# FFN block local attention: the ScalarE copies of turned probabilities and of attention output move from the end of a step to its start, with batch and drain loops adjusted

A Trainium2 kernel in raw Bass, reviewed for correctness before it was run.

## The reference

~~~python
import numpy as np
import jax
import jax.numpy as jnp
def _softmax(x, axis=-1):
    return jax.nn.softmax(x, axis=axis)
def _gelu(x):
    return jax.nn.gelu(x, approximate=True)
def _silu(x):
    return jax.nn.silu(x)
def _sigmoid(x):
    return jax.nn.sigmoid(x)
def _layernorm(x, axis=-1, eps=1e-05):
    m = jnp.mean(x, axis=axis, keepdims=True)
    v = jnp.var(x, axis=axis, keepdims=True)
    return (x - m) / jnp.sqrt(v + eps)
def _scatter_add(tgt, idx, src, axis=0):
    return tgt.at[idx].add(src)
def _segment_sum(src, seg, n):
    return jax.ops.segment_sum(src, seg, n)
kernel_name = 'mk_seq_postln_d1_jaxref_r8_9f8425'
def setup_inputs(seed: int=0):
    np.random.seed(seed)
    _w = jnp.asarray
    def _L0_attn_setup():
        import jax, jax.numpy as jnp
        import numpy as np
        H, KV, D = (8, 2, 32)
        RD = D // 4
        ROPE_THETA = 10000.0
        def _rope_cos_sin(seq_len, dtype):
            inv_freq = 1.0 / ROPE_THETA ** (jnp.arange(0, RD, 2, dtype=jnp.float32) / RD)
            pos = jnp.arange(seq_len, dtype=jnp.float32)
            freqs = pos[:, None] * inv_freq[None, :]
            emb = jnp.concatenate([freqs, freqs], axis=-1)
            return (jnp.cos(emb).astype(dtype), jnp.sin(emb).astype(dtype))
        def _apply_partial_rope(x, cos, sin):
            x_rot, x_pass = (x[..., :RD], x[..., RD:])
            half = RD // 2
            rot = jnp.concatenate([-x_rot[..., half:], x_rot[..., :half]], axis=-1)
            x_rot = x_rot * cos[None, None] + rot * sin[None, None]
            return jnp.concatenate([x_rot, x_pass], axis=-1)
        key = jax.random.key(seed)
        ks = jax.random.split(key, 5)
        B, S, hid = (4, 256, 128)
        s = 0.02
        return {'hidden_states': jax.random.normal(ks[0], (B, S, hid), jnp.float32), 'Wq': jax.random.normal(ks[1], (hid, H * D * 2), jnp.float32) * s, 'Wk': jax.random.normal(ks[2], (hid, KV * D), jnp.float32) * s, 'Wv': jax.random.normal(ks[3], (hid, KV * D), jnp.float32) * s, 'Wo': jax.random.normal(ks[4], (H * D, hid), jnp.float32) * s}
    _L0_attn_in = _L0_attn_setup()
    def _L0_ffn_setup():
        import jax, jax.numpy as jnp
        import numpy as np
        DIM = 128
        DEPTH = 2
        HEADS = 8
        DIM_HEAD = 64
        WINDOW = 64
        INNER = HEADS * DIM_HEAD
        HID = int(DIM * 4 * 2 / 3)
        B, N = (2, 1024)
        QK_SCALE = 8.0
        def shift_token(t):
            t1, t2 = jnp.split(t, 2, axis=-1)
            t2 = jnp.pad(t2, ((0, 0), (1, 0), (0, 0)))[:, :-1]
            return jnp.concatenate([t1, t2], axis=-1)
        def l2norm(t):
            return t / jnp.clip(jnp.linalg.norm(t, axis=-1, keepdims=True), 1e-12)
        def rotate_half(x):
            x1, x2 = jnp.split(x, 2, axis=-1)
            return jnp.concatenate([-x2, x1], axis=-1)
        def rotary_xpos(q, k):
            n = q.shape[-2]
            half_idx = jnp.arange(0, DIM_HEAD, 2, dtype=jnp.float32)
            inv_freq = 1.0 / 10000.0 ** (half_idx / DIM_HEAD)
            t = jnp.arange(n, dtype=jnp.float32)
            freqs = t[:, None] * inv_freq[None, :]
            freqs = jnp.concatenate([freqs, freqs], axis=-1)
            base = (half_idx + 0.4 * DIM_HEAD) / (1.4 * DIM_HEAD)
            power = (t - n // 2) / float(WINDOW // 2)
            scale = base[None, :] ** power[:, None]
            scale = jnp.concatenate([scale, scale], axis=-1)
            cos, sin = (jnp.cos(freqs), jnp.sin(freqs))
            q = q * cos * scale + rotate_half(q) * sin * scale
            k = k * cos / scale + rotate_half(k) * sin / scale
            return (q, k)
        def local_attention(q, k, v):
            b, h, n, d = q.shape
            w = n // WINDOW
            bq = q.reshape(b, h, w, WINDOW, d) * QK_SCALE
            bk = k.reshape(b, h, w, WINDOW, d)
            bv = v.reshape(b, h, w, WINDOW, d)
            def look_around(t):
                p = jnp.pad(t, ((0, 0), (0, 0), (1, 0), (0, 0), (0, 0)))
                return jnp.concatenate([p[:, :, :w], p[:, :, 1:]], axis=3)
            bk, bv = (look_around(bk), look_around(bv))
            bt = jnp.arange(n).reshape(w, WINDOW)
            btp = jnp.pad(bt, ((1, 0), (0, 0)), constant_values=-1)
            btk = jnp.concatenate([btp[:w], btp[1:]], axis=1)
            sim = jnp.einsum('bhwid,bhwjd->bhwij', bq, bk)
            i = bt[:, :, None]
            j = btk[:, None, :]
            mask = (i < j) | (i > j + WINDOW) | (j == -1)
            sim = jnp.where(mask, -jnp.finfo(sim.dtype).max, sim)
            attn = jax.nn.softmax(sim, axis=-1)
            out = jnp.einsum('bhwij,bhwjd->bhwid', attn, bv)
            return out.reshape(b, h, n, d)
        def _layer(x, wqkv, qs, ksc, wo, lg, lb, w1, b1, w2, b2):
            b, n, _ = x.shape
            h = shift_token(x)
            qkv = h @ wqkv
            q, k, v = jnp.split(qkv, 3, axis=-1)
            to_heads = lambda t: t.reshape(b, n, HEADS, DIM_HEAD).transpose(0, 2, 1, 3)
            q, k, v = (to_heads(q), to_heads(k), to_heads(v))
            q = l2norm(q) * qs
            k = l2norm(k) * ksc
            q, k = rotary_xpos(q, k)
            o = local_attention(q, k, v)
            o = o.transpose(0, 2, 1, 3).reshape(b, n, INNER)
            x = x + o @ wo
            h = shift_token(x)
            mu = h.mean(-1, keepdims=True)
            var = h.var(-1, keepdims=True)
            h = (h - mu) / jnp.sqrt(var + 1e-05) * lg + lb
            h = h @ w1 + b1
            a, g = jnp.split(h, 2, axis=-1)
            h = a * jax.nn.gelu(g, approximate=False)
            x = x + h @ w2 + b2
            return x
        key = jax.random.key(seed)
        ks = jax.random.split(key, 6)
        return {'x': jax.random.normal(ks[0], (B, N, DIM), jnp.float32), 'wqkv': jax.random.normal(ks[1], (DEPTH, DIM, 3 * INNER), jnp.float32) * 0.02, 'q_scale': jnp.ones((DEPTH, DIM_HEAD), jnp.float32), 'k_scale': jnp.ones((DEPTH, DIM_HEAD), jnp.float32), 'wo': jax.random.normal(ks[2], (DEPTH, INNER, DIM), jnp.float32) * 0.02, 'ln_g': jnp.ones((DEPTH, DIM), jnp.float32), 'ln_b': jnp.zeros((DEPTH, DIM), jnp.float32), 'w1': jax.random.normal(ks[3], (DEPTH, DIM, 2 * HID), jnp.float32) * 0.02, 'b1': jnp.zeros((DEPTH, 2 * HID), jnp.float32), 'w2': jax.random.normal(ks[4], (DEPTH, HID, DIM), jnp.float32) * 0.02, 'b2': jnp.zeros((DEPTH, DIM), jnp.float32)}
    _L0_ffn_in = _L0_ffn_setup()
    _d = {'L0_attn_hidden_states': _L0_attn_in['hidden_states'], 'L0_attn_Wq': _L0_attn_in['Wq'], 'L0_attn_Wk': _L0_attn_in['Wk'], 'L0_attn_Wv': _L0_attn_in['Wv'], 'L0_attn_Wo': _L0_attn_in['Wo'], 'L0_ffn_wqkv': _L0_ffn_in['wqkv'], 'L0_ffn_q_scale': _L0_ffn_in['q_scale'], 'L0_ffn_k_scale': _L0_ffn_in['k_scale'], 'L0_ffn_wo': _L0_ffn_in['wo'], 'L0_ffn_ln_g': _L0_ffn_in['ln_g'], 'L0_ffn_ln_b': _L0_ffn_in['ln_b'], 'L0_ffn_w1': _L0_ffn_in['w1'], 'L0_ffn_b1': _L0_ffn_in['b1'], 'L0_ffn_w2': _L0_ffn_in['w2'], 'L0_ffn_b2': _L0_ffn_in['b2']}
    _x0 = _d['L0_attn_hidden_states']
    _d['L0_attn_hidden_states'] = jax.random.normal(jax.random.fold_in(jax.random.key(seed), 1), (8, 512, 128), dtype=_x0.dtype)
    del _x0
    return _d
def reference(L0_attn_hidden_states, L0_attn_Wq, L0_attn_Wk, L0_attn_Wv, L0_attn_Wo, L0_ffn_wqkv, L0_ffn_q_scale, L0_ffn_k_scale, L0_ffn_wo, L0_ffn_ln_g, L0_ffn_ln_b, L0_ffn_w1, L0_ffn_b1, L0_ffn_w2, L0_ffn_b2):
    def _L0_attn_ref(hidden_states, Wq, Wk, Wv, Wo):
        import jax, jax.numpy as jnp
        import numpy as np
        H, KV, D = (8, 2, 32)
        RD = D // 4
        ROPE_THETA = 10000.0
        def _rope_cos_sin(seq_len, dtype):
            inv_freq = 1.0 / ROPE_THETA ** (jnp.arange(0, RD, 2, dtype=jnp.float32) / RD)
            pos = jnp.arange(seq_len, dtype=jnp.float32)
            freqs = pos[:, None] * inv_freq[None, :]
            emb = jnp.concatenate([freqs, freqs], axis=-1)
            return (jnp.cos(emb).astype(dtype), jnp.sin(emb).astype(dtype))
        def _apply_partial_rope(x, cos, sin):
            x_rot, x_pass = (x[..., :RD], x[..., RD:])
            half = RD // 2
            rot = jnp.concatenate([-x_rot[..., half:], x_rot[..., :half]], axis=-1)
            x_rot = x_rot * cos[None, None] + rot * sin[None, None]
            return jnp.concatenate([x_rot, x_pass], axis=-1)
        B, S, _ = hidden_states.shape
        G = H // KV
        qg = hidden_states @ Wq
        q, gate = (qg[..., :H * D], qg[..., H * D:])
        k = hidden_states @ Wk
        v = hidden_states @ Wv
        q = q.reshape(B, S, H, D).transpose(0, 2, 1, 3)
        k = k.reshape(B, S, KV, D).transpose(0, 2, 1, 3)
        v = v.reshape(B, S, KV, D).transpose(0, 2, 1, 3)
        cos, sin = _rope_cos_sin(S, q.dtype)
        q = _apply_partial_rope(q, cos, sin)
        k = _apply_partial_rope(k, cos, sin)
        qg4 = q.reshape(B, KV, G, S, D)
        scores = jnp.einsum('bkgsd,bktd->bkgst', qg4, k) / jnp.sqrt(jnp.asarray(D, q.dtype))
        attn = jax.nn.softmax(scores, axis=-1)
        out = jnp.einsum('bkgst,bktd->bkgsd', attn, v)
        out = out.reshape(B, H, S, D).transpose(0, 2, 1, 3).reshape(B, S, H * D)
        out = out * jax.nn.silu(gate)
        return out @ Wo
    def _L0_ffn_ref(x, wqkv, q_scale, k_scale, wo, ln_g, ln_b, w1, b1, w2, b2):
        import jax, jax.numpy as jnp
        import numpy as np
        DIM = 128
        DEPTH = 2
        HEADS = 8
        DIM_HEAD = 64
        WINDOW = 64
        INNER = HEADS * DIM_HEAD
        HID = int(DIM * 4 * 2 / 3)
        B, N = (2, 1024)
        QK_SCALE = 8.0
        def shift_token(t):
            t1, t2 = jnp.split(t, 2, axis=-1)
            t2 = jnp.pad(t2, ((0, 0), (1, 0), (0, 0)))[:, :-1]
            return jnp.concatenate([t1, t2], axis=-1)
        def l2norm(t):
            return t / jnp.clip(jnp.linalg.norm(t, axis=-1, keepdims=True), 1e-12)
        def rotate_half(x):
            x1, x2 = jnp.split(x, 2, axis=-1)
            return jnp.concatenate([-x2, x1], axis=-1)
        def rotary_xpos(q, k):
            n = q.shape[-2]
            half_idx = jnp.arange(0, DIM_HEAD, 2, dtype=jnp.float32)
            inv_freq = 1.0 / 10000.0 ** (half_idx / DIM_HEAD)
            t = jnp.arange(n, dtype=jnp.float32)
            freqs = t[:, None] * inv_freq[None, :]
            freqs = jnp.concatenate([freqs, freqs], axis=-1)
            base = (half_idx + 0.4 * DIM_HEAD) / (1.4 * DIM_HEAD)
            power = (t - n // 2) / float(WINDOW // 2)
            scale = base[None, :] ** power[:, None]
            scale = jnp.concatenate([scale, scale], axis=-1)
            cos, sin = (jnp.cos(freqs), jnp.sin(freqs))
            q = q * cos * scale + rotate_half(q) * sin * scale
            k = k * cos / scale + rotate_half(k) * sin / scale
            return (q, k)
        def local_attention(q, k, v):
            b, h, n, d = q.shape
            w = n // WINDOW
            bq = q.reshape(b, h, w, WINDOW, d) * QK_SCALE
            bk = k.reshape(b, h, w, WINDOW, d)
            bv = v.reshape(b, h, w, WINDOW, d)
            def look_around(t):
                p = jnp.pad(t, ((0, 0), (0, 0), (1, 0), (0, 0), (0, 0)))
                return jnp.concatenate([p[:, :, :w], p[:, :, 1:]], axis=3)
            bk, bv = (look_around(bk), look_around(bv))
            bt = jnp.arange(n).reshape(w, WINDOW)
            btp = jnp.pad(bt, ((1, 0), (0, 0)), constant_values=-1)
            btk = jnp.concatenate([btp[:w], btp[1:]], axis=1)
            sim = jnp.einsum('bhwid,bhwjd->bhwij', bq, bk)
            i = bt[:, :, None]
            j = btk[:, None, :]
            mask = (i < j) | (i > j + WINDOW) | (j == -1)
            sim = jnp.where(mask, -jnp.finfo(sim.dtype).max, sim)
            attn = jax.nn.softmax(sim, axis=-1)
            out = jnp.einsum('bhwij,bhwjd->bhwid', attn, bv)
            return out.reshape(b, h, n, d)
        def _layer(x, wqkv, qs, ksc, wo, lg, lb, w1, b1, w2, b2):
            b, n, _ = x.shape
            h = shift_token(x)
            qkv = h @ wqkv
            q, k, v = jnp.split(qkv, 3, axis=-1)
            to_heads = lambda t: t.reshape(b, n, HEADS, DIM_HEAD).transpose(0, 2, 1, 3)
            q, k, v = (to_heads(q), to_heads(k), to_heads(v))
            q = l2norm(q) * qs
            k = l2norm(k) * ksc
            q, k = rotary_xpos(q, k)
            o = local_attention(q, k, v)
            o = o.transpose(0, 2, 1, 3).reshape(b, n, INNER)
            x = x + o @ wo
            h = shift_token(x)
            mu = h.mean(-1, keepdims=True)
            var = h.var(-1, keepdims=True)
            h = (h - mu) / jnp.sqrt(var + 1e-05) * lg + lb
            h = h @ w1 + b1
            a, g = jnp.split(h, 2, axis=-1)
            h = a * jax.nn.gelu(g, approximate=False)
            x = x + h @ w2 + b2
            return x
        for l in range(DEPTH):
            x = _layer(x, wqkv[l], q_scale[l], k_scale[l], wo[l], ln_g[l], ln_b[l], w1[l], b1[l], w2[l], b2[l])
        return x
    x = L0_attn_hidden_states
    x = _layernorm(x + _L0_attn_ref(x, L0_attn_Wq, L0_attn_Wk, L0_attn_Wv, L0_attn_Wo), axis=-1)
    x = _layernorm(x + _L0_ffn_ref(x, L0_ffn_wqkv, L0_ffn_q_scale, L0_ffn_k_scale, L0_ffn_wo, L0_ffn_ln_g, L0_ffn_ln_b, L0_ffn_w1, L0_ffn_b1, L0_ffn_w2, L0_ffn_b2), axis=-1)
    return x
_drawn_inputs = setup_inputs
def setup_inputs(seed=0):
    import zlib
    import numpy as np
    out = dict(_drawn_inputs(seed))
    spreads = {'L0_ffn_q_scale': (1.0, 0.6),
     'L0_ffn_k_scale': (1.0, 0.6),
     'L0_ffn_ln_g': (1.0, 0.6),
     'L0_ffn_ln_b': (0.0, 0.8),
     'L0_ffn_b1': (0.0, 0.8),
     'L0_ffn_b2': (0.0, 0.422)}
    factors = {'L0_attn_Wq': 8.0,
     'L0_attn_Wk': 8.0,
     'L0_attn_Wv': 8.0,
     'L0_attn_Wo': 8.0,
     'L0_ffn_wqkv': 3.78,
     'L0_ffn_wo': 3.773,
     'L0_ffn_w1': 6.213,
     'L0_ffn_w2': 6.124}
    for name, (base, spread) in spreads.items():
        noise = np.random.default_rng([zlib.crc32(name.encode()), seed]).standard_normal(out[name].shape)
        drawn = base * np.exp(spread * noise) if base else spread * noise
        out[name] = jnp.asarray(drawn.astype(out[name].dtype))
    for name, factor in factors.items():
        out[name] = (out[name] * factor).astype(out[name].dtype)
    return out
~~~

## The kernel before

This version passed the check below.

Parts that the change does not touch are left out, as marked.

~~~python
from contextlib import ExitStack
import concourse.bass as bass
from concourse import mybir
ALU = mybir.AluOpType
ACT = mybir.ActivationFunctionType
F32 = mybir.dt.float32
F32R = mybir.dt.float32r
BF16 = mybir.dt.bfloat16
I32 = mybir.dt.int32
AX_X = mybir.AxisListType.X
P = 128
B, S, C = 8, 512, 128
TT = S // P
LN_EPS = 1e-5
H, KV, D = 8, 2, 32
G = H // KV
NQK = (H + KV) * D
NQKV = NQK + KV * D
RD = D // 4
SPLIT = 3 * D
SM_SCALE = float(D) ** -0.5
LAYERS, LH, LD, W = 2, 8, 64, 64
INNER = LH * LD
PAIRS = LH // 2
KW = W + P
QK_SCALE = 8.0
MASKED = -1e38
HID = 341
HT = (HID + P - 1) // P
HSIZE = [min(P, HID - P * i) for i in range(HT)]
B1A, B1G, LNG, LNB, B2, NCOLS = 0, HT, 2 * HT, 2 * HT + 1, 2 * HT + 2, 2 * HT + 3
XW = S + 2
# ... lines 33 to 59 left out
NEWTON_STEPS = 3
# ... lines 61 to 70 left out
RSQRT_LINKS = 4 + 3 * NEWTON_STEPS
# ... lines 72 to 91 left out
LAYERNORM_LINKS = 3 * TT + 1 + RSQRT_LINKS
def global_attention_block(nc, io, xtok, xs, ident):
    with ExitStack() as ctx:
        def sb(name, shape, dt=F32):
            return ctx.enter_context(nc.sbuf_tensor(name, shape, dt))
        signals = []
        def signal(name, per, lead=1, unit=1):
            s = Signal(ctx.enter_context(nc.semaphore(name)), per, lead, unit)
            signals.append(s)
            return s
        ps = ctx.enter_context(nc.psum_tensor("ps_a", [P, 8, 512], F32))
        S_BANK, ST_BANK, HEAD_BANK, O_BANK, DEN_BANK, TAIL_BANK = 0, 2, 4, 5, 6, 7
        NST = 2
        NH = H + KV
        HEAD = [("xT", 0)] + [("qkv", t) for t in range(TT)] + [("gate", g) for g in range(KV)]
        HEAD += [("turn", H + g) for g in range(KV)] + [("turn", h) for h in range(H)]
        NP = len(HEAD)
        PIECE = {piece: k for k, piece in enumerate(HEAD)}
        FIRST_TURN = PIECE["turn", H]
        SLOTS = {
# ... lines 112 to 120 left out
        WEIGHTED = {5: (0, 0, [0]), 6: (0, 0, [1]), 7: (0, 0, [2]), 0: (1, 0, [3]),
                    1: (1, 1, [0, 1]), 2: (1, 1, [2]), 3: (1, 1, [3])}
        OUT_COPY = {0: 0, 3: 1}
# ... lines 124 to 149 left out
        consts_in = ctx.enter_context(nc.semaphore("consts_in"))
        xtok_in = ctx.enter_context(nc.semaphore("xtok_in"))
        consts_set = ctx.enter_context(nc.semaphore("consts_set"))
        passed = ctx.enter_context(nc.semaphore("passed"))
# ... lines 154 to 211 left out
        CONSTS = 7 * 16
        SETS = 4
# ... lines 214 to 248 left out
        def _(pe):
# ... lines 250 to 276 left out
            def scores(n, p, h, half):
                if h == 0 and half == 0:
                    pe.wait_ge(head_read.sem, head_read.at(n, PIECE["turn", 5] + 1))
                    pe.wait_ge(max_ready.sem, max_ready.past(n, 2 * H))
                else:
                    pe.wait_ge(max_ready.sem, max_ready.at(n, 2 * h + half))
                if h >= 6 and half == 0:
                    pe.wait_ge(head_read.sem, head_read.at(n, PIECE["turn", h] + 1))
                for t in range(2):
# ... lines 286 to 327 left out
            def n_has_next(n):
                return not (isinstance(n, int) and n == B - 1)
            def turn_result(n):
                pe.wait_ge(norm_link.sem, norm_link.at(n, norm_link.per - 1))
# ... lines 332 to 335 left out
            def batch(n, p, cur, nxt, prev):
                for j in range(H):
# ... lines 338 to 358 left out
                    slot(2)
                    if j == 5 and prev:
                        out_project(n - 1)
                    if j == 7 and prev:
                        turn_result(n - 1)
            def head(n, p):
# ... lines 365 to 368 left out
        def _(act):
# ... lines 370 to 388 left out
            def exponentials(n, h, tiles):
                for t in tiles:
                    i = h * TT + t
                    act.wait_ge(st_done.sem, st_done.at(n, i + 1))
                    if h % G == 0 and t == 0:
                        act.wait_ge(pv_done.sem, pv_done.past(n, (h // G + 1) * TT))
                    act.activation(probs[:, h // G, h % G, t, :], ps[:, ST_BANK + i % NST, :], ACT.Exp,
                                   scale=SM_SCALE).then_inc(exp_ready.sem, 1)
            def batch(n, p, cur, nxt, prev):
                for j in range(H):
# ... lines 399 to 405 left out
                    slot(0)
                    if j in OUT_COPY and prev:
                        g = OUT_COPY[j]
                        act.wait_ge(pv_done.sem, pv_done.at(n - 1, (g + 1) * TT))
# ... lines 410 to 417 left out
                    slot(2)
                    if j == 7 and prev:
                        act.wait_ge(xn_turned.sem, xn_turned.at(n - 1, 1))
                        act.copy(xs[0:64, n - 1, 0:S], ps[0:64, TAIL_BANK, :]).then_inc(xs_ready.sem, 1)
# ... lines 422 to 428 left out
        def _(dve):
# ... lines 430 to 477 left out
            def batch(n, p, cur, nxt, prev):
# ... lines 479 to 482 left out
                for j in range(H):
                    for half in range(2):
                        if cur:
                            maxima(n, j, half)
                        if j in (1, 4) and prev:
                            g = (j - 1) // 3
                            reciprocals(n - 1, rden_chain, g, half)
# ... lines 490 to 515 left out
def ffn_block(nc, io, xtok, xs, ident):
    with ExitStack() as ctx:
        def sb(name, shape, dt=F32):
            return ctx.enter_context(nc.sbuf_tensor(name, shape, dt))
        signals = []
        def signal(name, per, lead=1, unit=1):
            s = Signal(ctx.enter_context(nc.semaphore(name)), per, lead, unit)
            signals.append(s)
            return s
        ps = ctx.enter_context(nc.psum_tensor("ps_b", [P, 8, 512], F32))
        PT_BANK, O_BANK, HEAD_BANK = 4, 6, 7
        NU = PAIRS * TT
        HEAD = [("proj", t, j) for t in range(TT) for j in range(2)] + [("proj", t, 2) for t in range(TT)]
        HEAD += [("turn", j, a) for a in range(PAIRS) for j in (1, 0)]
        NP = len(HEAD)
        PIECE = {piece: k for k, piece in enumerate(HEAD)}
        FIRST_TURN = PIECE["turn", 1, 0]
        LATE = [("turn", 1, PAIRS - 1), ("turn", 0, PAIRS - 1)]
        SLOTS = {0: [(0, x) for x in LATE]}
        SLOTS |= {1 + i // 2: [(1, HEAD[i]), (1, HEAD[i + 1])] for i in range(0, 3 * TT, 2)}
        SLOTS |= {12 + a: [(1, ("turn", 1, a)), (1, ("turn", 0, a))] for a in range(PAIRS - 1)}
        OUT_STEP = 4
        T_LAG, O_LAG = 3, 4
        COS_STEP, NORM_STEP, ROT_STEP = 3, 5, 4
        ROTATED = [3 * (k + 1) for k in range(TT)] + [3 * TT + 4 * (k + 1) for k in range(TT)]
# ... lines 541 to 562 left out
        NPB = 4
# ... lines 564 to 579 left out
        BW, CW = 4, 4
        consts_in = ctx.enter_context(nc.semaphore("b_consts_in"))
        consts_set = ctx.enter_context(nc.semaphore("b_consts_set"))
        consts_cast = ctx.enter_context(nc.semaphore("b_consts_cast"))
        passed = ctx.enter_context(nc.semaphore("b_passed"))
# ... lines 585 to 623 left out
        def over_batches(engine, l, head, batch, drain):
# ... lines 625 to 632 left out
            drain(n0 + B, B, 0, cur=False, nxt=False, prev=True)
        def lagged(n, p, u, lag, cur, prev):
            return (n, p, u - lag, cur) if u >= lag else (n - 1, 1 - p, u - lag + NU, prev)
        def slot_pieces(n, p, u, cur, nxt):
# ... lines 637 to 673 left out
        def _(pool):
# ... lines 675 to 699 left out
            def batch(n, b, p, cur, nxt, prev):
                for u in range(NU):
                    if nxt and u == 0:
                        head_start(n + 1, b + 1)
                    if nxt and COS_STEP <= u < COS_STEP + 2 * TT:
                        cosines(n + 1, u - COS_STEP)
                    ln, lp, lu, there = lagged(n, p, u, 1, cur, prev)
                    if there:
                        normalise(ln, lu)
            def head(n, b, p):
                head_start(n, b)
# ... lines 711 to 743 left out
        SETS = 4
        @block.tensor
        def _(pe):
# ... lines 747 to 767 left out
                        pe.wait_ge(x_added.sem, x_added.past(n, 2, 2))
                    last = pe.matmul(bank, hT[:, i * P:(i + 1) * P], wqkv[:, j * INNER:(j + 1) * INNER],
                                     start=True, stop=True)
                else:
                    if k == FIRST_TURN:
                        pe.wait_ge(rot_link.sem, rot_link.at(n, rot_link.per))
                    for t in range(TT):
                        last = pe.transpose(bank[:, t * P:(t + 1) * P], qk[:, t, i, j * P:(j + 1) * P], ident[:])
                last.then_inc(head_done.sem, 1)
            def scores(n, p, u):
                a, t = u // TT, u % TT
                if t == 0:
                    pe.wait_ge(kT_ready.sem, kT_ready.at(n, a + 1))
                    pe.wait_ge(qT_ready.sem, qT_ready.at(n, a + 1))
                if u >= 2:
                    pe.wait_ge(exp_ready.sem, exp_ready.at(n, 2 * (u - 2) + 2))
                else:
                    pe.wait_ge(exp_ready.sem, exp_ready.past(n, 2 * (u - 2 + NU) + 2))
                for r in range(2):
                    rows = slice(LD * r, LD * r + LD)
                    pe.matmul(ps[:, 2 * (u % 2) + r, 0:KW], qT[rows, a, t * P:(t + 1) * P], kT[rows, a, t * P:t * P + KW],
                              start=True, stop=False)
                for r in range(2):
                    last = pe.matmul(ps[:, 2 * (u % 2) + r, 0:KW], identb[:], maskb[:, 0 if t == 0 else 1, :],
                                     start=False, stop=True)
                last.then_inc(s_done.sem, 1)
            def turn_probs(n, u):
                pe.wait_ge(norm_ready.sem, norm_ready.at(n, 2 * u + 2))
                if u >= 2:
                    pe.wait_ge(pT_ready.sem, pT_ready.at(n, u - 1))
                else:
                    pe.wait_ge(pT_ready.sem, pT_ready.past(n, u - 1 + NU))
                for r in range(2):
                    for m in range(2):
                        last = pe.transpose(ps[:, PT_BANK + u % 2, (2 * r + m) * P:(2 * r + m + 1) * P],
                                            probs[:, u % NPB, r, m * P:(m + 1) * P], ident[:])
                last.then_inc(p_turned.sem, 1)
            def weighted(n, p, u):
                a, t = u // TT, u % TT
                pe.wait_ge(pT_ready.sem, pT_ready.at(n, u + 1))
                if t == 0:
                    pe.wait_ge(oT_ready.sem, oT_ready.at(n, a))
                for r in range(2):
                    h = 2 * a + r
                    pe.matmul(ps[LD * r:LD * r + LD, O_BANK, t * P:(t + 1) * P], v[p][:, t + 1, h * LD:(h + 1) * LD],
                              pT[:, u % 2, r, 1, :], start=True, stop=False)
                for r in range(2):
                    h = 2 * a + r
                    last = pe.matmul(ps[LD * r:LD * r + LD, O_BANK, t * P:(t + 1) * P], v[p][W:P, t, h * LD:(h + 1) * LD],
                                     pT[W:P, u % 2, r, 0, :], start=False, stop=True)
                last.then_inc(pv_done.sem, 1)
            def out_project(n, after):
                pe.wait_ge(oT_ready.sem, oT_ready.at(n, PAIRS))
                if after is not None:
                    head_bank_free(n + 2, after)
                else:
                    pe.wait_ge(qT_ready.sem, qT_ready.at(n, PAIRS))
                for a in range(PAIRS):
                    last = pe.matmul(ps[:, HEAD_BANK, :], wo[:, a, :], oT[:, a, :], start=(a == 0), stop=(a == PAIRS - 1))
                last.then_inc(wo_done.sem, 1)
            FIRST_AFTER_OUT = [SLOTS[OUT_STEP + 1][0][1]]
            def batch(n, b, p, cur, nxt, prev):
                for u in range(NU):
                    pieces = slot_pieces(n, p, u, cur, nxt)
                    if cur:
                        scores(n, p, u)
                    for x in pieces[:1]:
                        piece(*x)
                    ln, lp, lu, there = lagged(n, p, u, T_LAG, cur, prev)
                    if there:
                        turn_probs(ln, lu)
                    for x in pieces[1:]:
                        piece(*x)
                    ln, lp, lu, there = lagged(n, p, u, O_LAG, cur, prev)
                    if there:
                        weighted(ln, lp, lu)
                    if u == OUT_STEP and prev:
                        out_project(n - 1, PIECE[SLOTS[OUT_STEP][1][1]] + 1 if nxt else None)
            def head(n, b, p):
                for x in early:
                    piece(n, p, x)
            def drain(n, b, p, cur, nxt, prev):
                for u in range(OUT_STEP + 1):
                    if u < T_LAG:
                        turn_probs(n - 1, u - T_LAG + NU)
                    if u < O_LAG:
                        weighted(n - 1, 1 - p, u - O_LAG + NU)
                out_project(n - 1, None)
            def turn_h(n):
                pe.wait_ge(hc_ready.sem, hc_ready.at(n, 1))
                pe.wait_ge(hg_ready.sem, hg_ready.past(n, 1))
                for t in range(TT):
                    last = pe.transpose(ps[:, 0, t * P:(t + 1) * P], hc[0][:, t * P:(t + 1) * P], ident[:])
                last.then_inc(hc_turned.sem, 1)
            def turn_hn(n):
                pe.wait_ge(ln_link.sem, ln_link.at(n, ln_link.per))
                for t in range(TT):
                    last = pe.transpose(ps[:, 0, t * P:(t + 1) * P], hn[0][:, t, :], ident[:])
                last.then_inc(hn_turned.sem, 1)
            def up(n):
                pe.wait_ge(hg_ready.sem, hg_ready.at(n, 1))
                for i in range(HT):
                    m = HSIZE[i]
                    for a in (1, 0):
                        bank = 1 + 2 * i + a
                        pe.wait_ge(mid_ready.sem, mid_ready.past(n, i + 1))
                        pe.matmul(ps[0:m, bank, :], w1[:, a * HID + i * P:a * HID + i * P + m], hg[:],
                                  start=True, stop=True).then_inc(up_done.sem, 1)
            def down(n):
                for i in range(HT):
                    m = HSIZE[i]
                    pe.wait_ge(mid_ready.sem, mid_ready.at(n, i + 1))
                    if i == 0:
                        pe.wait_ge(x_out.sem, x_out.past(n, 2))
                    last = pe.matmul(ps[:, 7, :], w2[0:m, i, :], mid[0:m, i, :], start=(i == 0), stop=(i == HT - 1))
                last.then_inc(down_done.sem, 1)
            def ffn_first(n, b):
                turn_h(n)
                turn_hn(n)
            def ffn(n, b, nxt):
                if nxt:
                    turn_h(n + 1)
                up(n)
                if nxt:
                    turn_hn(n + 1)
                down(n)
            with pe.Fori(0, LAYERS) as l:
                pe.wait_ge(bw_loaded.sem, bw_loaded.at(l, BW))
                pe.wait_ge(mid_ready.sem, mid_ready.at(l * B - 1, HT))
                pe.wait_ge(hg_ready.sem, hg_ready.at(l * B - 1, 1))
                pe.wait_ge(x_out.sem, x_out.at(l * B - 1, 2))
                pe.sem_inc(passed, 1)
                over_batches(pe, l, head, batch, drain)
                pe.wait_ge(cw_loaded.sem, cw_loaded.at(l, CW))
                pe.wait_ge(x_added.sem, x_added.at(l * B + B - 1, 2))
                pe.wait_ge(exp_ready.sem, exp_ready.at(l * B + B - 1, 2 * NU))
                pe.wait_ge(pT_ready.sem, pT_ready.at(l * B + B - 1, NU))
                pe.wait_ge(oT_ready.sem, oT_ready.at(l * B + B - 1, PAIRS))
                pe.sem_inc(passed, 1)
                over_ffn(pe, l, ffn_first, ffn)
            pe.wait_ge(mid_ready.sem, mid_ready.at(LAYERS * B - 1, HT))
            pe.wait_ge(hg_ready.sem, hg_ready.at(LAYERS * B - 1, 1))
            pe.sem_inc(passed, 1)
            with pe.Fori(0, B // 2) as m:
                for p in range(2):
                    n = m * 2 + p
                    pe.wait_ge(f_copied.sem, f_copied.at(n, 2))
                    pe.wait_ge(f_link.sem, f_link.past(n, 1, 2))
                    for t in range(TT):
                        last = pe.transpose(ps[:, p, t * P:(t + 1) * P], hc[p][:, t * P:(t + 1) * P], ident[:])
                    last.then_inc(f_turned.sem, 1)
        @block.scalar
        def _(act):
            act.wait_ge(consts_set, SETS)
            def read_piece(n, p, name):
                kind, i, j = name
                if kind == "turn":
                    if i:
                        act.wait_ge(head_done.sem, head_done.at(n, PIECE[name] + 1))
                        act.wait_ge(s_done.sem, s_done.past(n, (j + 1) * TT))
                        act.copy(kT[:, j, W:], ps[:, HEAD_BANK, :]).then_inc(kT_ready.sem, 1)
                    return
                act.wait_ge(head_done.sem, head_done.at(n, PIECE[name] + 1))
                if j < 2:
                    k = 2 * i + j
                    act.wait_ge(ss_ready.sem, ss_ready.at(n, k - 1))
                    act.copy(qk[:, i, j, :], ps[:, HEAD_BANK, :]).then_inc(proj_read.sem, 1)
                    act.wait_ge(proj_read.sem, proj_read.at(n, k + 1))
                    act.activation(sq[:, j, :], qk[:, i, j, :], ACT.Square).then_inc(sq_ready.sem, 1)
                else:
                    act.wait_ge(pv_done.sem, pv_done.past(n, NU, 2))
                    act.copy(v[p][:, i + 1, :], ps[:, HEAD_BANK, :]).then_inc(proj_read.sem, 1)
            def exponentials(n, p, u):
                a, t = u // TT, u % TT
                act.wait_ge(bias_ready.sem, bias_ready.at(n, u + 1))
                if u >= NPB:
                    act.wait_ge(p_turned.sem, p_turned.at(n, u - NPB + 1))
                else:
                    act.wait_ge(p_turned.sem, p_turned.past(n, u - NPB + 1 + NU))
                for r in range(2):
                    h = 2 * a + r
                    act.activation(probs[:, u % NPB, r, W:W + KW], ps[:, 2 * (u % 2) + r, 0:KW],
                                   ACT.Exp, scale=rn[p][:, t, 0, h:h + 1], bias=bias[:, u, r:r + 1],
                                   accum_out=den[:, u, r:r + 1]).then_inc(exp_ready.sem, 1)
            def copy_pT(n, u):
                act.wait_ge(p_turned.sem, p_turned.at(n, u + 1))
                if u >= 2:
                    act.wait_ge(pv_done.sem, pv_done.at(n, u - 1))
                else:
                    act.wait_ge(pv_done.sem, pv_done.past(n, u - 1 + NU))
                act.copy(pT[:, u % 2].rearrange("p r m q -> p (r m q)"), ps[:, PT_BANK + u % 2, :]).then_inc(pT_ready.sem, 1)
            def copy_oT(n, a):
                act.wait_ge(pv_done.sem, pv_done.at(n, (a + 1) * TT))
                act.wait_ge(wo_done.sem, wo_done.past(n, 1))
                act.copy(oT[:, a, :], ps[:, O_BANK, :]).then_inc(oT_ready.sem, 1)
            def step_tail(n, p, u, cur, prev):
                ln, lp, lu, there = lagged(n, p, u, T_LAG, cur, prev)
                if there:
                    copy_pT(ln, lu)
                ln, lp, lu, there = lagged(n, p, u, O_LAG, cur, prev)
                if there and lu % TT == TT - 1:
                    copy_oT(ln, lu // TT)
            def batch(n, b, p, cur, nxt, prev):
                for u in range(NU):
                    pieces = slot_pieces(n, p, u, cur, nxt)
                    for x in pieces[:1]:
                        read_piece(*x)
                    if cur:
                        exponentials(n, p, u)
                    for x in pieces[1:]:
                        read_piece(*x)
                    step_tail(n, p, u, cur, prev)
            def head(n, b, p):
                for x in early:
                    read_piece(n, p, x)
            def drain(n, b, p, cur, nxt, prev):
                for u in range(O_LAG):
                    if u < T_LAG:
                        copy_pT(n - 1, u - T_LAG + NU)
                copy_oT(n - 1, PAIRS - 1)
            def scale_h(n):
                act.wait_ge(hn_turned.sem, hn_turned.at(n, 1))
                act.wait_ge(up_done.sem, up_done.past(n, 2 * HT))
                act.activation(hg[:], ps[:, 0, :], ACT.Identity, scale=cols[:, LNG:LNG + 1],
                               bias=cols[:, LNB:LNB + 1]).then_inc(hg_ready.sem, 1)
            def ffn(n, b, nxt):
                for i in range(HT):
                    m = HSIZE[i]
                    act.wait_ge(up_done.sem, up_done.at(n, 2 * i + 1))
                    act.wait_ge(mid_ready.sem, mid_ready.past(n, i + 1))
                    act.activation(gelu[0:m, i, :], ps[0:m, 2 + 2 * i, :], ACT.Gelu,
                                   bias=cols[0:m, B1G + i:B1G + i + 1]).then_inc(gelu_ready.sem, 1)
                if nxt:
                    scale_h(n + 1)
            with act.Fori(0, LAYERS) as l:
                over_batches(act, l, head, batch, drain)
                act.wait_ge(cw_loaded.sem, cw_loaded.at(l, CW))
                over_ffn(act, l, lambda n, b: scale_h(n), ffn)
        @block.vector
        def _(dve):
            dve.wait_ge(consts_set, SETS)
            def linker(sig, n):
                return Chain(dve, sig, n, passed)
            def squares(n, k):
                t, j = k // 2, k % 2
                dve.wait_ge(sq_ready.sem, sq_ready.at(n, k + 1))
                dve.tensor_reduce(ss[:, t, j, :], sq[:, j, :].rearrange("p (h d) -> p h d", d=LD), AX_X,
                                  ALU.add).then_inc(ss_ready.sem, 1)
            def norms(n, p, link, k):
                if k == 0:
                    dve.wait_ge(ss_ready.sem, ss_ready.at(n, 2 * TT))
                    rsqrt_guess(dve, link, ss[:].rearrange("p t j h -> p (t j h)"), small, 1e-24)
                    return
                rsqrt_newton(dve, link, k - 1, rn[p][:].rearrange("p t j h -> p (t j h)"), small)
                if k == NEWTON_STEPS:
                    link(dve.tensor_scalar(rn[p][:, :, 0, :], rn[p][:, :, 0, :], QK_SCALE, None, ALU.mult))
            def rotate(n, p, link, k):
                j, t = k // TT, k % TT
                x, r, a = (z.rearrange("p (h d) -> p h d", d=LD) for z in (qk[:, t, j, :], rot[:, t, j, :], part[:]))
                hd = LD // 2
                sin = tab[:, t, j, 1:2, :].to_broadcast([P, LH, LD])
                dve.wait_ge(proj_read.sem, proj_read.at(n, PIECE["proj", t, j] + 1))
                link.add(dve.tensor_tensor(a[:, :, 0:hd], x[:, :, hd:LD], sin[:, :, 0:hd], ALU.mult))
                link(dve.tensor_tensor(a[:, :, hd:LD], x[:, :, 0:hd], sin[:, :, hd:LD], ALU.mult))
                dve.wait_ge(cos_ready.sem, cos_ready.at(n, k + 1))
                link(dve.tensor_tensor(x, r, a, ALU.add))
                if j:
                    nrm = rn[p][:, t, 1, :].rearrange("p (h o) -> p h o", o=1).to_broadcast([P, LH, LD])
                    link(dve.tensor_tensor(x, x, nrm, ALU.mult))
            def maxima(n, p, u):
                a, t = u // TT, u % TT
                dve.wait_ge(s_done.sem, s_done.at(n, u + 1))
                b2 = 2 * (u % 2)
                dve.tensor_reduce(nmax[:, u, :], ps[:, b2:b2 + 2, 0:KW], AX_X, ALU.max, negate=True).then_inc(max_ready.sem, 1)
                dve.wait_ge(max_ready.sem, max_ready.at(n, u + 1))
                dve.tensor_tensor(bias[:, u, :], nmax[:, u, :], rn[p][:, t, 0, 2 * a:2 * a + 2], ALU.mult).then_inc(bias_ready.sem, 1)
            def denominators(n, u):
                dve.wait_ge(exp_ready.sem, exp_ready.at(n, 2 * u + 2))
                dve.wait_ge(norm_ready.sem, norm_ready.past(n, 2 * u + 2))
                dve.reciprocal(rden[:, u, :], den[:, u, :]).then_inc(rden_ready.sem, 1)
            def copy_qT(n, a):
                dve.wait_ge(head_done.sem, head_done.at(n, PIECE["turn", 0, a] + 1))
                dve.wait_ge(s_done.sem, s_done.past(n, (a + 1) * TT))
                dve.tensor_copy(qT[:, a, :], ps[:, HEAD_BANK, :]).then_inc(qT_ready.sem, 1)
            def add_x(n, b):
                dve.wait_ge(wo_done.sem, wo_done.at(n, 1))
                for r in range(2):
                    x = xs[64 * r:64 * r + 64, b, r:r + S]
                    dve.tensor_tensor(x, ps[64 * r:64 * r + 64, HEAD_BANK, :], x, ALU.add).then_inc(x_added.sem, 1)
            def batch(n, b, p, cur, nxt, prev):
                rn_chain, rot_chain = linker(rn_link, n + 1), linker(rot_link, n + 1)
                for u in range(NU):
                    pieces = slot_pieces(n, p, u, cur, nxt)
                    if cur:
                        maxima(n, p, u)
                    ln, lp, lu, there = lagged(n, p, u, 1, cur, prev)
                    if there:
                        denominators(ln, lu)
                    for xn, xp, (kind, i, j) in pieces:
                        if kind == "proj" and j < 2:
                            squares(xn, 2 * i + j)
                        if kind == "turn" and not i:
                            copy_qT(xn, j)
                    if u == OUT_STEP and prev:
                        add_x(n - 1, b - 1)
                    if nxt:
                        if NORM_STEP <= u <= NORM_STEP + NEWTON_STEPS:
                            norms(n + 1, 1 - p, rn_chain, u - NORM_STEP)
                        if ROT_STEP <= u < ROT_STEP + 2 * TT:
                            rotate(n + 1, 1 - p, rot_chain, u - ROT_STEP)
            def head(n, b, p):
                for k in range(2 * TT):
                    squares(n, k)
                chain = linker(rn_link, n)
                for k in range(NEWTON_STEPS + 1):
                    norms(n, p, chain, k)
                chain = linker(rot_link, n)
                for k in range(2 * TT):
                    rotate(n, p, chain, k)
                for a in range(PAIRS - 1):
                    copy_qT(n, a)
            def drain(n, b, p, cur, nxt, prev):
                denominators(n - 1, NU - 1)
                add_x(n - 1, b - 1)
            def layernorm(n):
                dve.wait_ge(hc_turned.sem, hc_turned.at(n, 1))
                dve.wait_ge(hn_turned.sem, hn_turned.past(n, 1))
                layernorm_steps(dve, linker(ln_link, n), ps[:, 0, :].rearrange("p (t c) -> p t c", c=C), hn[0], stats,
                                mv, rstd, lnsmall)
            def ffn(n, b, nxt):
                if nxt:
                    layernorm(n + 1)
                for i in range(HT):
                    m = HSIZE[i]
                    dve.wait_ge(gelu_ready.sem, gelu_ready.at(n, i + 1))
                    dve.wait_ge(up_done.sem, up_done.at(n, 2 * i + 2))
                    dve.wait_ge(down_done.sem, down_done.past(n, 1))
                    dve.scalar_tensor_tensor(out=mid[0:m, i, :], in0=ps[0:m, 1 + 2 * i, :], scalar=cols[0:m, B1A + i:B1A + i + 1],
                                             in1=gelu[0:m, i, :], op0=ALU.add, op1=ALU.mult).then_inc(mid_ready.sem, 1)
                dve.wait_ge(down_done.sem, down_done.at(n, 1))
                dve.wait_ge(hc_ready.sem, hc_ready.at(n, 1))
                for r in range(2):
                    rows = slice(64 * r, 64 * r + 64)
                    x = xs[rows, b, r:r + S]
                    dve.scalar_tensor_tensor(out=x, in0=ps[rows, 7, :], scalar=cols[rows, B2:B2 + 1], in1=x,
                                             op0=ALU.add, op1=ALU.add).then_inc(x_out.sem, 1)
            with dve.Fori(0, LAYERS) as l:
                dve.wait_ge(tab_ready.sem, tab_ready.at(l, 6))
                dve.sem_inc(passed, 1)
                over_batches(dve, l, head, batch, drain)
                over_ffn(dve, l, lambda n, b: layernorm(n), ffn)
            dve.wait_ge(hn_turned.sem, hn_turned.at(LAYERS * B - 1, 1))
            dve.sem_inc(passed, 1)
            with dve.Fori(0, B // 2) as m:
                for p in range(2):
                    n = m * 2 + p
                    dve.wait_ge(f_turned.sem, f_turned.at(n, 1))
                    dve.wait_ge(f_stored[p].sem, f_stored[p].past(m, 1))
                    link = linker(f_link, n)
                    link(dve.tensor_tensor(hn[p][:], ps[:, p, :].rearrange("p (t c) -> p t c", c=C),
                                           xtok[:, bass.ds(n * TT, TT), :], ALU.add))
                    layernorm_steps(dve, link, hn[p], hn[p], stats, mv, rstd, lnsmall)
def build(nc, io):
    with ExitStack() as ctx:
        ident = ctx.enter_context(nc.sbuf_tensor("ident_sb", [P, P], F32))
        xtok = ctx.enter_context(nc.sbuf_tensor("xtok", [P, B * TT, C], F32))
        xs = ctx.enter_context(nc.sbuf_tensor("xs", [P, B, XW], F32))
        global_attention_block(nc, io, xtok, xs, ident)
        ffn_block(nc, io, xtok, xs, ident)
def shape_constants():
    import numpy as np
    f = np.float32
    inv = (f(1.0) / f(10000.0) ** (np.arange(0, RD, 2, dtype=f) / f(RD))).astype(f)
    fr = np.arange(S, dtype=f)[:, None] * inv[None, :]
    c, s = np.cos(fr), np.sin(fr)
    rope = np.stack([np.concatenate([c, c], 1), np.concatenate([-s, s], 1)], 1).astype(f)
    half = np.arange(0, LD, 2, dtype=f)
    inv = (f(1.0) / f(10000.0) ** (half / f(LD))).astype(f)
    t = np.arange(S, dtype=f)
    fr = t[:, None] * inv[None, :]
    base = (half + f(0.4 * LD)) / f(1.4 * LD)
    power = (t - f(S // 2)) / f(W // 2)
    scale = (base[None, :] ** power[:, None]).astype(f)
    c, s = np.cos(fr), np.sin(fr)
    two = lambda a, b: np.concatenate([a, b], 1)
    q = np.stack([two(c * scale, c * scale), two(-s * scale, s * scale)], 1)
    k = np.stack([two(c / scale, c / scale), two(-s / scale, s / scale)], 1)
    xpos = np.stack([q, k], 1).astype(f)
    i, j = np.arange(P)[:, None], np.arange(KW)[None, :] - W
    seen = (j <= i) & (j >= i - W)
    mask = np.stack([np.where(seen & (j >= 0), 0, MASKED), np.where(seen, 0, MASKED)], 1).astype(f)
    return {"rope": rope, "xpos": xpos, "mask": mask, "ident": np.eye(P, dtype=f)}
def kernel(**inputs):
    import numpy as np
    import concourse.bacc as bacc
    from concourse.bass_utils import run_bass_kernel_spmd
    names = {
        "x": "L0_attn_hidden_states", "wq": "L0_attn_Wq", "wk": "L0_attn_Wk", "wv": "L0_attn_Wv", "wo": "L0_attn_Wo",
        "wqkv": "L0_ffn_wqkv", "qs": "L0_ffn_q_scale", "ks": "L0_ffn_k_scale", "lwo": "L0_ffn_wo",
        "w1": "L0_ffn_w1", "w2": "L0_ffn_w2",
    }
    arrays = {short: np.ascontiguousarray(inputs[name]) for short, name in names.items()}
    cols = np.zeros((LAYERS, P, NCOLS), np.float32)
    b1 = np.asarray(inputs["L0_ffn_b1"])
    for first, offset in ((B1A, 0), (B1G, HID)):
        for i, m in enumerate(HSIZE):
            cols[:, 0:m, first + i] = b1[:, offset + P * i:offset + P * i + m]
    for at, name in ((LNG, "L0_ffn_ln_g"), (LNB, "L0_ffn_ln_b"), (B2, "L0_ffn_b2")):
        cols[:, :, at] = np.asarray(inputs[name])
    arrays["cols"] = cols
    arrays.update(shape_constants())
    nc = bacc.Bacc("TRN2", target_bir_lowering=False, num_devices=1)
    io = {k: nc.dram_tensor("in_" + k, a.shape, mybir.dt.from_np(a.dtype), kind="ExternalInput").ap()
          for k, a in arrays.items()}
    io["out"] = nc.dram_tensor("out_x", (B, S, C), F32, kind="ExternalOutput").ap()
# ... lines 1183 to 1186 left out
~~~

## The change

The ScalarE loop of the local-attention pipeline now takes its PSUM evacuations, `copy_pT` and `copy_oT`, at the head of a step, before reading projection pieces and issuing the exponentials. Since the start of step u+1 is the end of step u, each copy's lag grows by one: `O_LAG` for the probabilities and `O_LAG + 1` for the output. The helper `step_tail` goes away. The drain is extended to four probability copies because the last batch no longer makes its final copy itself.

~~~diff
--- before.py
+++ after.py
@@ -959,32 +959,29 @@
             def copy_oT(n, a):
                 act.wait_ge(pv_done.sem, pv_done.at(n, (a + 1) * TT))
                 act.wait_ge(wo_done.sem, wo_done.past(n, 1))
                 act.copy(oT[:, a, :], ps[:, O_BANK, :]).then_inc(oT_ready.sem, 1)
-            def step_tail(n, p, u, cur, prev):
-                ln, lp, lu, there = lagged(n, p, u, T_LAG, cur, prev)
-                if there:
-                    copy_pT(ln, lu)
-                ln, lp, lu, there = lagged(n, p, u, O_LAG, cur, prev)
-                if there and lu % TT == TT - 1:
-                    copy_oT(ln, lu // TT)
             def batch(n, b, p, cur, nxt, prev):
                 for u in range(NU):
+                    ln, lp, lu, there = lagged(n, p, u, O_LAG, cur, prev)
+                    if there:
+                        copy_pT(ln, lu)
+                    ln, lp, lu, there = lagged(n, p, u, O_LAG + 1, cur, prev)
+                    if there and lu % TT == TT - 1:
+                        copy_oT(ln, lu // TT)
                     pieces = slot_pieces(n, p, u, cur, nxt)
                     for x in pieces[:1]:
                         read_piece(*x)
                     if cur:
                         exponentials(n, p, u)
                     for x in pieces[1:]:
                         read_piece(*x)
-                    step_tail(n, p, u, cur, prev)
             def head(n, b, p):
                 for x in early:
                     read_piece(n, p, x)
             def drain(n, b, p, cur, nxt, prev):
                 for u in range(O_LAG):
-                    if u < T_LAG:
-                        copy_pT(n - 1, u - T_LAG + NU)
+                    copy_pT(n - 1, u - O_LAG + NU)
                 copy_oT(n - 1, PAIRS - 1)
             def scale_h(n):
                 act.wait_ge(hn_turned.sem, hn_turned.at(n, 1))
                 act.wait_ge(up_done.sem, up_done.past(n, 2 * HT))
~~~

## The check

The check is the build for the chip, then a run in the instruction-level simulator with its race detector on. The run must end, and the outputs must be finite and agree with the reference within bounds. The ways it can end:

A. it passes
B. a data race: two accesses to the same memory (SBUF, PSUM or DRAM) that nothing orders, a PSUM bank conflict among them
C. a semaphore race: a wait that different increments can meet, or an increment or clear that is not ordered with a wait and can change what the wait sees
D. deadlock or hang: instructions wait on each other for ever, whether the build finds the cycle, the simulator stops, or the run times out
E. NaN or inf turns up in an output or on the way
F. wrong values: finite, but they differ from the reference by more than the check allows
G. a read of memory that was never written or still holds another tile's data, or an access out of bounds
H. the build refuses the kernel: no space, an operand or instruction that the hardware rules do not allow, or a check of the builder such as low-precision accumulation
I. the chip stops the program with an error

## The review, before the run

The change touches only the ScalarE stream of `ffn_block`. With `NU = 16`, `TT = 4`, `T_LAG = 3` and `O_LAG = 4`, the copies can be listed step by step.

**Order inside a batch.** Before, the end of step u ran `copy_pT(u-3)` and, if u-4 ended a pair, `copy_oT`. Now the start of step u+1 runs `copy_pT(u+1-4)` and tests u+1-5. These are the same units between the same neighbours, so the ScalarE order is unchanged there.

**Batch to batch.** Step 0 of the next batch gets `lagged(..., 0, O_LAG, ...)` = unit 12 of n-1, so `copy_pT(n-1, 12)`. It also gets unit 11 at lag 5, so `copy_oT(n-1, 2)`. Step 4 gets unit 15, so `copy_oT(n-1, 3)`. That makes 16 `pT_ready` and 4 `oT_ready` increments per batch, all before `out_project` at `OUT_STEP`. In the first batch `prev` is false, so nothing runs early.

**PSUM banks and buffers in steady state.** `PT_BANK + u % 2` is written by `turn_probs` behind `pT_ready` and read behind `p_turned`. `pT[:, u % 2]` is reused behind `pv_done.at(n, u - 1)`. `O_BANK` is rewritten behind `oT_ready.at(n, a)`, and `oT` behind `wo_done.past(n, 1)`. None of these waits changed, so no new race or bank conflict appears. Operands, shapes and numerics are untouched.

**The drain deserves the least trust.** No following batch picks up what the last batch defers.

- For `copy_pT`, the last batch reaches unit 15-4 = 11. The drain runs `copy_pT(n - 1, u - O_LAG + NU)` for 12, 13, 14 and 15. This is complete.
- For `copy_oT`, the last batch at lag 5 reaches unit 10. The pair ends in that range are unit 3 (step 8) and unit 7 (step 12), so it copies a = 0 and a = 1. Unit 11, which is a = 2, belongs to step 16.
- The drain holds only `copy_oT(n - 1, PAIRS - 1)`, which is a = 3. Nothing copies a = 2.

The old code copied a = 2 at the end of step 15 (15-4 = 11), so its drain needed only a = 3. The extra lag was carried into the drain for `copy_pT` but not for `copy_oT`. The last batch of a layer yields at most three `oT_ready` increments instead of four.

**Who stalls.** PE's drain at u = 0 runs `turn_probs(13)`, whose needs are met: `copy_pT(11)` ran in the batch. It then enters `weighted(12)`, where a = 3 and t = 0. `pT_ready.at(n, 13)` is met by the drain's `copy_pT(12)`. Next comes `pe.wait_ge(oT_ready.sem, oT_ready.at(n, a))`, which wants three copies of this batch; only two have been made.

ScalarE finishes `copy_pT(12)` and `copy_pT(13)`, then enters `copy_pT(14)`. That waits for `p_turned.at(n, 15)`, which comes from `turn_probs(14)` in PE's drain at u = 1, behind the blocked `weighted(12)`. The only remaining `copy_oT` sits behind `copy_pT(15)` and itself needs `pv_done` at 16. PE waits for ScalarE and ScalarE waits for PE.

VectorE then blocks in `add_x` on `wo_done`, because `out_project` is never reached. Even without the inner cycle, `out_project` would wait for `oT_ready.at(n, PAIRS)`, one more than ever arrives.

**When.** The stall falls in the first layer's drain, after all eight batches, so no output is written. The missing copy would leave stale data in `oT[:, 2, :]`, but no engine gets far enough to read it. The left-out lines of `over_batches` could hide another copy only if they issued one for ScalarE alone. That is unlikely, since `over_batches` is shared by the engines and its last line calls `drain`.

**Closed.** `step_tail` has no other caller in the code shown. `T_LAG` is still used by PE. The other engines' loops are unchanged.

Chances: A 2%, B 1%, C 1%, D 94%, E 0.5%, F 1%, G 0.2%, H 0.2%, I 0.1%.

Forecast: D

## The result

The version deadlocked.

~~~text
DeadlockException: Deadlock detected!
simulate(): machine quiescent with 23 timeline(s) still parked — deadlock:
  core 0 I-10310: parked on SemWait { wait: SyncWait { sync_type: semaphore, id: 152, ant_name: Some("b_wo_done"), wait_mode: sem_ge_reg, wait_value: None, wait_reg: Some("DVE_tmp_10307") }, receive_overhead_ns: 7 }
  core 0 I-10311: parked on DeviceAcquire { device: Engine { engine: DVE, component: WAIT_STAGE }, role: OTHER, parts: DeviceParts { mask: 65535, mode: 0 } }
  core 0 I-10313: parked on DeviceAcquire { device: Engine { engine: DVE, component: WAIT_STAGE }, role: OTHER, parts: DeviceParts { mask: 65535, mode: 0 } }
  core 0 I-10862: parked on SemWait { wait: SyncWait { sync_type: semaphore, id: 152, ant_name: Some("b_wo_done"), wait_mode: sem_ge_reg, wait_value: None, wait_reg: Some("SP_tmp_3752") }, receive_overhead_ns: 0 }
  core 0 I-4624: parked on SemWait { wait: SyncWait { sync_type: semaphore, id: 155, ant_name: Some("c_h_turned"), wait_mode: sem_ge_reg, wait_value: None, wait_reg: Some("Pool_tmp_4621") }, receive_overhead_ns: 8 }
  core 0 I-6643: parked on DeviceAcquire { device: Engine { engine: PE, component: WAIT_STAGE }, role: OTHER, parts: DeviceParts { mask: 65535, mode: 0 } }
  core 0 I-6643: parked on SemWait { wait: SyncWait { sync_type: semaphore, id: 151, ant_name: Some("b_oT_ready"), wait_mode: sem_ge_reg, wait_value: None, wait_reg: Some("PE_tmp_6260") }, receive_overhead_ns: 29 }
  core 0 I-6644: parked on DeviceAcquire { device: Engine { engine: PE, component: WAIT_STAGE }, role: OTHER, parts: DeviceParts { mask: 65535, mode: 0 } }
  core 0 I-6645: parked on DeviceAcquire { device: Engine { engine: PE, component: WAIT_STAGE }, role: OTHER, parts: DeviceParts { mask: 65535, mode: 0 } }
  core 0 I-6646: parked on DeviceAcquire { device: Engine { engine: PE, component: WAIT_STAGE }, role: OTHER, parts: DeviceParts { mask: 65535, mode: 0 } }
  core 0 I-6648: parked on DeviceAcquire { device: Engine { engine: PE, component: WAIT_STAGE }, role: OTHER, parts: DeviceParts { mask: 65535, mode: 0 } }
  core 0 I-8284: parked on SemWait { wait: SyncWait { sync_type: semaphore, id: 148, ant_name: Some("b_p_turned"), wait_mode: sem_ge_reg, wait_value: None, wait_reg: Some("Activation_tmp_8132") }, receive_overhead_ns: 4 }
  Core 0: ACT waits for PE, PE waits for ACT.
  The program has branches, so an instruction said to be still to come may never run.
[cut]
~~~

## The repair

A later version passed the same check. Against the failing version:

~~~diff
--- before.py
+++ after.py
@@ -954,39 +954,41 @@
                 if u >= 2:
                     act.wait_ge(pv_done.sem, pv_done.at(n, u - 1))
                 else:
                     act.wait_ge(pv_done.sem, pv_done.past(n, u - 1 + NU))
                 act.copy(pT[:, u % 2].rearrange("p r m q -> p (r m q)"), ps[:, PT_BANK + u % 2, :]).then_inc(pT_ready.sem, 1)
             def copy_oT(n, a):
                 act.wait_ge(pv_done.sem, pv_done.at(n, (a + 1) * TT))
                 act.wait_ge(wo_done.sem, wo_done.past(n, 1))
                 act.copy(oT[:, a, :], ps[:, O_BANK, :]).then_inc(oT_ready.sem, 1)
+            def copies(n, p, u, cur, prev):
+                ln, lp, lu, there = lagged(n, p, u, O_LAG, cur, prev)
+                if there:
+                    copy_pT(ln, lu)
+                ln, lp, lu, there = lagged(n, p, u, O_LAG + 1, cur, prev)
+                if there and lu % TT == TT - 1:
+                    copy_oT(ln, lu // TT)
             def batch(n, b, p, cur, nxt, prev):
                 for u in range(NU):
-                    ln, lp, lu, there = lagged(n, p, u, O_LAG, cur, prev)
-                    if there:
-                        copy_pT(ln, lu)
-                    ln, lp, lu, there = lagged(n, p, u, O_LAG + 1, cur, prev)
-                    if there and lu % TT == TT - 1:
-                        copy_oT(ln, lu // TT)
+                    copies(n, p, u, cur, prev)
                     pieces = slot_pieces(n, p, u, cur, nxt)
                     for x in pieces[:1]:
                         read_piece(*x)
                     if cur:
                         exponentials(n, p, u)
                     for x in pieces[1:]:
                         read_piece(*x)
             def head(n, b, p):
                 for x in early:
                     read_piece(n, p, x)
             def drain(n, b, p, cur, nxt, prev):
                 for u in range(O_LAG):
-                    copy_pT(n - 1, u - O_LAG + NU)
+                    copies(n, p, u, cur, prev)
                 copy_oT(n - 1, PAIRS - 1)
             def scale_h(n):
                 act.wait_ge(hn_turned.sem, hn_turned.at(n, 1))
                 act.wait_ge(up_done.sem, up_done.past(n, 2 * HT))
                 act.activation(hg[:], ps[:, 0, :], ACT.Identity, scale=cols[:, LNG:LNG + 1],
                                bias=cols[:, LNB:LNB + 1]).then_inc(hg_ready.sem, 1)
             def ffn(n, b, nxt):
                 for i in range(HT):
                     m = HSIZE[i]
~~~

## Which parts matter

Each of these was run through the same check:

- only the part of the repair at lines 963 to 970 (from `def batch(n, b, p, cur, nxt, prev):`) of the failing version: deadlocked, as before

## Why

**The fault.** The change puts the ScalarE copies at the head of a step and raises each lag by one. `copy_pT` goes from `T_LAG` = 3 to `O_LAG` = 4, and `copy_oT` goes from `O_LAG` = 4 to `O_LAG + 1` = 5. With `NU` = 16, work that the last batch used to finish at the end of step 15 now belongs to a step 16. Only the drain can stand in for that step.

- Units due for `copy_pT` there are 12, 13, 14 and 15. The new line `copy_pT(n - 1, u - O_LAG + NU)` issues all four.
- The unit due for `copy_oT` at step 16 is 16 - 5 = 11, so a = 2. The drain still holds only `copy_oT(n - 1, PAIRS - 1)`, which is a = 3.

In the last batch, the pair ends that reach lag 5 are units 3 and 7, at steps 8 and 12. So the last batch gets `copy_oT` for a = 0 and a = 1 and never for a = 2.

**The two engines in code order.**

- PE, end of the last batch: `turn_probs` 12, `weighted` 11. Its drain then runs `turn_probs` 13, `weighted` 12, `turn_probs` 14, and so on.
- ScalarE drain: `copy_pT` 12, 13, 14, 15, then `copy_oT` for a = 3.

`weighted` 12 has a = 3 and t = 0, so PE stops at `pe.wait_ge(oT_ready.sem, oT_ready.at(n, a))`. It wants three copies of this batch, and two have been made. `turn_probs` 14 comes after it in PE's stream.

ScalarE completes `copy_pT` 12 and 13, which need nothing of PE later than `turn_probs` 13. At `copy_pT` 14 it waits for `p_turned` at 15, the increment of that blocked `turn_probs` 14. The only `copy_oT` left in this drain comes later in ScalarE's stream.

So PE waits for ScalarE's copy and ScalarE waits for PE's transpose. The message agrees: PE is parked on `b_oT_ready`, ScalarE on `b_p_turned`, with "ACT waits for PE, PE waits for ACT". The DVE wait on `b_wo_done` follows, since `add_x` needs `out_project`, which PE never reaches.

**The repair.** The drain line `copies(n, p, u, cur, prev)` removes the fault. At drain u = 0, `lagged` at lag 4 gives unit 12 and at lag 5 gives unit 11, so `copy_pT` 12 is followed by `copy_oT` for a = 2. That copy waits for `pv_done` at 12, which `weighted` 11 supplies in PE's last batch step. PE then gets its third `oT_ready`. At u = 1 to 3 the lag-5 units are 12 to 14, none of them a pair end, so nothing is copied twice. The missing copy is really made, so this is a cure.

The helper `copies` only gives the drain something to call. Replacing the inline lines in `batch` by that call changes no instruction, and that part alone "deadlocked, as before".

**A smaller repair, not run.** Add `copy_oT(n - 1, PAIRS - 2)` to the drain between the `copy_pT` of 12 and of 14. Put next to the final `copy_oT`, after the loop, it would by the same order still deadlock.

**Not settled.** The awaited values sit in registers and are not printed, so that this is the first layer's drain comes from counting the code. The waits of SP on `b_wo_done` and of Pool on `c_h_turned` belong to lines left out above. They fit engines waiting for PE to go on.

## On a chip

A chip should hang as well (not run): the increment that each of the two engines awaits sits in the other's program order behind the instruction at which that other engine waits, and the Trainium skill's page "Debugging Trainium Hangs" names an unsatisfiable set of semaphore waits as a cause of kernel-level hangs. That page has an execute that outlives its limit end in `NRT_TIMEOUT` or status 1204.

## The review in hindsight

The review was right, in both letter and cause. The deciding step was to list, for each of the two copies separately, which unit the last batch reaches and which units the drain issues: "Unit 11, which is a = 2, belongs to step 16", followed by "Nothing copies a = 2."

It then followed both instruction streams to their stopping points, PE at `weighted(12)` and ScalarE at `copy_pT(14)`. The semaphores in the message, `b_oT_ready` and `b_p_turned`, are those two waits, and the forecast that VectorE blocks on `wo_done` was borne out too.

One step was lighter than the rest. For `turn_probs(13)` it says "whose needs are met" and names only `copy_pT(11)`, while that function also waits on `norm_ready`. Pool's `batch` normalises unit 13 at lag 1, in step 14 of the last batch, so the conclusion holds.

## What to carry to other kernels

When a stage of a software pipeline gets a longer lag, list for every action at that lag the units the last trip reaches and the units the drain issues. Together they must cover each unit of that trip for which the action is due exactly once. Do this for the rare actions as well, such as a copy made once every `TT` steps: here the frequent copy was carried into the drain and the rare one was not. Place the missing action by the other engine's order too, because an increment issued after a wait that depends on it never arrives.
